# A change to a kernel

A Trainium2 kernel in Tile. Each change is traced through the code before it is run; then its result is given, and at the end why.

## The inputs

From the reference program:

~~~python
kernel_name = 'mk_gnn_resnorm_d1_gnn_160_9e9229'
def setup_inputs(seed: int = 0):
    np.random.seed(seed)
    _w = jnp.asarray
    def _rec_inputs():
        import jax
        import jax.numpy as jnp
        _gk = jax.random.key(seed)
        x = -1.686e-05 + 1 * jax.random.normal(jax.random.fold_in(_gk, 1), (50000, 160), jnp.float32)
        _s = jax.random.randint(jax.random.fold_in(_gk, 2), (800000,), 0, 50000, jnp.int32)
        _d = jax.random.randint(jax.random.fold_in(_gk, 3), (800000,), 0, 50000, jnp.int32)
        _loop = jnp.arange(50000, dtype=jnp.int32)
        src = jnp.concatenate([_s, _d, _loop])
        dst = jnp.concatenate([_d, _s, _loop])
        _o = jnp.argsort(dst, stable=True)
        src = src[_o]
        dst = dst[_o]
        edge_attr_4 = (-0.000107899 + 1.00008 * jax.random.normal(jax.random.fold_in(_gk, 11), (1650000, 4), jnp.float32))
        return x, src, dst, edge_attr_4
    x, src, dst, edge_attr_4 = _rec_inputs()
    def _L0_gnn_setup():
        import jax, jax.numpy as jnp
        import numpy as np
        N, E = (50000, 800000)
        MUL0, MUL1 = (64, 32)
        D = MUL0 + 3 * MUL1
        INV3 = float(1.0 / np.sqrt(3.0))
        INV6 = float(1.0 / np.sqrt(6.0))
        C0 = float(1.0 / np.sqrt(MUL0 + MUL1))
        C1 = float(np.sqrt(3.0 / (MUL0 + 2 * MUL1)))
        LIN_S = float(1.0 / np.sqrt(MUL0))
        LIN_V = float(1.0 / np.sqrt(MUL1))
        key = jax.random.key(seed)
        ks = jax.random.split(key, 10)
        x = jax.random.normal(ks[0], (N, D), dtype=jnp.float32)
        sh = jax.random.normal(ks[1], (E, 4), dtype=jnp.float32)
        edge_index = jax.random.randint(ks[2], (2, E), 0, N, dtype=jnp.int64)
        W1 = jax.random.normal(ks[3], (MUL0, MUL0), dtype=jnp.float32)
        W2 = jax.random.normal(ks[4], (MUL1, MUL0), dtype=jnp.float32)
        W3 = jax.random.normal(ks[5], (MUL0, MUL1), dtype=jnp.float32)
        W4 = jax.random.normal(ks[6], (MUL1, MUL1), dtype=jnp.float32)
        W5 = jax.random.normal(ks[7], (MUL1, MUL1), dtype=jnp.float32)
        Ws = jax.random.normal(ks[8], (MUL0, MUL0), dtype=jnp.float32)
        Wv = jax.random.normal(ks[9], (MUL1, MUL1), dtype=jnp.float32)
        return {'x': x, 'sh': sh, 'W1': W1, 'W2': W2, 'W3': W3, 'W4': W4, 'W5': W5, 'Ws': Ws, 'Wv': Wv, 'edge_index': edge_index}
    _L0_gnn_all = _L0_gnn_setup()
    _L0_gnn_in = {k: v for k, v in _L0_gnn_all.items() if k in ('W1', 'W2', 'W3', 'W4', 'W5', 'Ws', 'Wv', )}
    del _L0_gnn_all
    return {
        "x": x,
        "src": src,
        "dst": dst,
        "edge_attr_4": edge_attr_4,
        "L0_gnn_W1": _L0_gnn_in["W1"],
        "L0_gnn_W2": _L0_gnn_in["W2"],
        "L0_gnn_W3": _L0_gnn_in["W3"],
        "L0_gnn_W4": _L0_gnn_in["W4"],
        "L0_gnn_W5": _L0_gnn_in["W5"],
        "L0_gnn_Ws": _L0_gnn_in["Ws"],
        "L0_gnn_Wv": _L0_gnn_in["Wv"],
    }
~~~

## The kernel

This version passes the check below. Parts that the changes do not touch are left out, as marked.

~~~python
# ... lines 1 to 5 stand in the diff
from concourse._compat import with_exitstack
from concourse.bass import ds
# ... lines 8 to 13 stand in the diff
AX = mybir.AxisListType
ET = mybir.EngineType
PSUM = bass.MemoryType.PSUM
P = 128
MUL0, MUL1 = 64, 32
D = MUL0 + 3 * MUL1
NK = 4
EPS = 1e-5
HALF = 0.5
C0 = HALF / math.sqrt(MUL0 + MUL1)
C1 = HALF * math.sqrt(3.0 / (MUL0 + 2 * MUL1))
INV3 = 1.0 / math.sqrt(3.0)
INV6 = 1.0 / math.sqrt(6.0)
LIN_S = 1.0 / math.sqrt(MUL0)
LIN_V = 1.0 / math.sqrt(MUL1)
W = 32
# ... lines 30 to 37 stand in the diff
    nb = n_nodes // nblk
# ... lines 39 to 55 stand in the diff
    make_identity(nc, ident)
    eps_t = const.tile([P, 1], F32, name="eps_t")
    nc.gpsimd.memset(eps_t, EPS * HALF * HALF)
    slots = const.tile([P, P], F32, name="slots")
    nc.gpsimd.iota(slots, pattern=[[1, P]], base=0, channel_multiplier=0, allow_small_or_imprecise_dtypes=True)
    BWa = const.tile([P, NK, D], F32, name="BWa")
    BWb = const.tile([D - P, NK, D], F32, name="BWb")
    more = const.tile([1, 2], I32, name="more")
    src1 = src.rearrange("(e o) -> e o", o=1)
    xbytes = x.bitcast(U8).rearrange("n f -> (n f)")
    dst1 = dst.rearrange("(e o) -> e o", o=1)
    def weights(wp, psum):
        BV = wp.tile([MUL1, 3, NK, D], F32, name="BV")
        nc.vector.memset(BWa[0:MUL0], 0.0)
        nc.vector.memset(BV, 0.0)
        wsb = {}
        for name, w in (("W1", W1), ("W2", W2), ("W3", W3), ("W4", W4), ("W5", W5), ("Ws", Ws), ("Wv", Wv)):
            wsb[name] = wp.tile(list(w.shape), F32, name=name)
            nc.scalar.dma_start(wsb[name], w)
        def product(a, b):
            ra, ca = wsb[a].shape
            cb = wsb[b].shape[1]
            pt = psum.tile([ca, ra], F32, name="pt", tag="misc")
            nc.tensor.transpose(pt, wsb[a], ident[:ra, :ra])
            at = wp.tile([ca, ra], F32, name=f"{a}T")
            nc.vector.tensor_copy(at, pt)
            pp = psum.tile([ra, cb], F32, name="pp", tag="misc")
            nc.tensor.matmul(pp, at, wsb[b], start=True, stop=True)
            return pp
        def vec(rows, i):
            return rows[:, MUL0:D].rearrange("p (w i) -> p w i", i=3)[:, :, i]
        pp = product("W1", "Ws")
        nc.vector.tensor_scalar_mul(BWa[0:MUL0, 0, 0:MUL0], pp, C0 * LIN_S)
        pp = product("W3", "Wv")
        for i in range(3):
            nc.vector.tensor_scalar_mul(vec(BWa[0:MUL0, i + 1, :], i), pp, C1 * INV3 * LIN_V)
        pp = product("W2", "Ws")
        for l in range(3):
            nc.vector.tensor_scalar_mul(BV[:, l, l + 1, 0:MUL0], pp, C0 * INV3 * LIN_S)
        pp = product("W4", "Wv")
        for l in range(3):
            nc.vector.tensor_scalar_mul(vec(BV[:, l, 0, :], l), pp, C1 * INV3 * LIN_V)
        pp = product("W5", "Wv")
        for l in range(3):
            for j, i, sign in (((l + 1) % 3, (l + 2) % 3, 1.0), ((l + 2) % 3, (l + 1) % 3, -1.0)):
                nc.vector.tensor_scalar_mul(vec(BV[:, l, j + 1, :], i), pp, sign * C1 * INV6 * LIN_V)
        BVd = dram.tile([3 * MUL1, NK * D], F32, name="BVd")
        nc.scalar.dma_start(BVd.rearrange("(u l) o -> u (l o)", l=3), BV.rearrange("u l k o -> u (l k o)"))
        nc.scalar.dma_start(BWa[MUL0:P].rearrange("p k o -> p (k o)"), BVd[0:P - MUL0])
        nc.scalar.dma_start(BWb.rearrange("p k o -> p (k o)"), BVd[P - MUL0:3 * MUL1])
    def norm1(pool, ph, xt, n):
        y = pool.tile([P, D], F32, name="y")
        nc.vector.scalar_tensor_tensor(y[:n], ph, 0.0, xt, op0=ALU.max, op1=ALU.add)
        st = pool.tile([P, 6], F32, name="st")
        nc.vector.bn_stats(st[:n], y[:n])
        mv = pool.tile([P, 2], F32, name="mv")
        nc.vector.bn_aggr(mv[:n], st[:n])
        return y, mv
    def norm2(pool, mv, n):
# ... lines 115 to 182 stand in the diff
        def gather(placed, u, n, others):
            xg = rowp.tile([P, PG * G, D], F32, name="xg")
            for j in range(n - len(others)):
                nc.gpsimd.indirect_dma_start(
                    out=xg[:, j, :], out_offset=None, in_=x,
                    in_offset=bass.IndirectOffsetOnAxis(ap=placed[0][:, u + j:u + j + 1], axis=0))
            return [xg[:, j, :] for j in range(n - len(others))] + others
        def spread(placed, u, n):
            si, rel, pk = placed
            hot = op.tile([P, PG * G, W], F32, name="hot")
            nc.vector.tensor_tensor(hot[:, :n], slotsP[:, 0:W].unsqueeze(1).to_broadcast([P, n, W]),
                                    rel[:, u:u + n].unsqueeze(2).to_broadcast([P, n, W]), op=ALU.is_equal)
            ha = op.tile([P, PG * G, NK, W], F32, name="ha")
            nc.vector.tensor_tensor(ha[:, :n], hot[:, :n].unsqueeze(2).to_broadcast([P, n, NK, W]),
# ... lines 197 to 211 stand in the diff
            for f0, f1 in ((0, P), (P, D)):
                pt = psM.tile([P, QG, P], F32, name="pt", tag="misc")
                g = 0
                for A, n in pairs:
                    for i in range(n):
# ... lines 217 to 224 stand in the diff
            ph = psM.tile([P, D], F32, name="phc", tag="misc")
            i = 0
            for at, bw in zip(parts, (BWa, BWb)):
                for k in range(NK):
                    nc.tensor.matmul(ph[:ng * W], at[:, k, :ng].rearrange("f g w -> f (g w)"), bw[:, k, :],
# ... lines 230 to 236 stand in the diff
            return nb, slice(b * P, b * P + nb)
        def nodes(b):
# ... lines 239 to 266 stand in the diff
                if q >= len(pairs) or pairs[q][2] < PG:
                    break
                s, g, ng = pairs[q]
                u = (g - s * SG + ng) * G - 1 - len(helped.get(q, []))
                helped.setdefault(q, []).insert(0, (eng, h))
                for i, p in enumerate(at):
                    batches.setdefault(p, []).append((eng, h, q, s, u, i))
                first += period
        fetched = {}
        def fetch(p):
            for eng, h, q, s, u, i in batches.get(p, []):
# ... lines 278 to 321 stand in the diff
            placed[s] = place(raws.pop(s))
        raws, has = {}, {}
# ... lines 324 to 331 stand in the diff
            rows = gather(placed[s], (g - s * SG) * G, ng * G,
                          [fetched.pop((p, h)) for _, h in helped.get(p, [])])
# ... lines 334 to 347 stand in the diff
                f(*args)
        while later:
            for f, args in later.pop(min(later)):
# ... lines 351 to 371 stand in the diff
        return nc.values_load(more[0:1, i:i + 1], min_val=0, max_val=most,
                              skip_runtime_bounds_check_because="0 or the number of passes")
    JU = NU // P
    mm_d = dram.tile([2, NU], F32, name="mm_d")
    tab_d = dram.tile([2, NB], I32, name="tab_d")
    tab = const.tile([1, 2, NB], I32, name="tab")
    base = const.tile([P, NB], F32, name="base")
    CB = math.ceil(NB / P)
    while NB % CB:
        CB += 1
    PB = NB // CB
    SEG = JU * max(s for s in range(1, 17) if P % s == 0)
    once_more = flag(0, 1)
    with tc.tile_pool(name="up", bufs=1) as up, tc.tile_pool(name="us", bufs=2) as us, tc.For_i(0, once_more, 1):
        nc.gpsimd.iota(base, pattern=[[NBLK, NB]], base=0, channel_multiplier=0, allow_small_or_imprecise_dtypes=True)
# ... lines 387 to 394 left out
        nc.gpsimd.iota(lob, pattern=[[NBLK, CB]], base=0, channel_multiplier=NBLK * CB,
                       allow_small_or_imprecise_dtypes=True)
        nc.gpsimd.iota(hib, pattern=[[NBLK, CB]], base=NBLK, channel_multiplier=NBLK * CB,
                       allow_small_or_imprecise_dtypes=True)
        nseg = NU // SEG
        far = up.tile([PB, 2, CB, nseg], F32, name="far2")
# ... lines 401 to 409 left out
                hit = us.tile([PB, SEG], F32, name="hit")
                nc.vector.tensor_scalar(hit, seg[:, 1], lob[:, c:c + 1], None, op0=ALU.is_ge)
                nc.vector.scalar_tensor_tensor(hit, seg[:, 0], hib[:, c:c + 1], hit, op0=ALU.is_lt, op1=ALU.mult)
                at = us.tile([PB, 2, SEG], F32, name="at")
# ... lines 414 to 416 left out
        nc.vector.tensor_reduce(ends, far, axis=AX.X, op=ALU.max)
# ... lines 418 to 420 left out
        ti = up.tile([PB, 2, CB], I32, name="ti")
# ... lines 422 to 428 left out
    with tc.tile_pool(name="edges2", bufs=2) as ep, tc.tile_pool(name="ops2", bufs=2) as op, \
            tc.tile_pool(name="node2", bufs=1) as np_, tc.tile_pool(name="psA2", bufs=2, space=PSUM) as psA, \
            tc.tile_pool(name="psF2", bufs=1, space=PSUM) as psF:
        blocks = flag(1, NB)
        with tc.For_i(0, blocks, 1) as b:
# ... lines 434 to 467 left out
            for f0, f1 in ((0, P), (P, D)):
                pt = psF.tile([P, NK, P], F32, name="pt2")
                for k in range(NK):
                    nc.tensor.transpose(pt[:f1 - f0, k, :NBLK], acc[:, k, f0:f1], ident[:NBLK, :NBLK])
                at = np_.tile([f1 - f0, NK, NBLK], F32, name=f"ac{f0}")
                nc.scalar.copy(at, pt[:f1 - f0, :, :NBLK])
                parts.append(at)
            ph = psF.tile([NBLK, D], F32, name="ph2")
            i = 0
            for at, bw in zip(parts, (BWa, BWb)):
                for k in range(NK):
                    nc.tensor.matmul(ph, at[:, k, :], bw[:, k, :], start=i == 0, stop=i == 2 * NK - 1)
                    i += 1
            row = ds(b * NBLK, NBLK)
# ... lines 482 to 488 stand in the diff
    import concourse.bacc as bacc
    from concourse.bass_utils import run_bass_kernel_spmd
    x = np.ascontiguousarray(inputs["x"])
    src, dst, attr = (np.asarray(inputs[k]) for k in ("src", "dst", "edge_attr_4"))
    n_nodes, n_edges = x.shape[0], src.shape[0]
    pad = plan(n_nodes, n_edges)[4] * P - n_edges
    arrays = {
        "in_x": x,
        "in_src": np.concatenate([src, np.zeros(pad, src.dtype)]),
        "in_dst": np.concatenate([dst, np.full(pad, n_nodes, dst.dtype)]),
        "in_attr": np.concatenate([attr, np.zeros((pad, attr.shape[1]), attr.dtype)]),
# ... lines 500 to 510 left out
~~~

## The check

Each version is built for the chip and then run in the instruction-level simulator with its race detector on. The run must end, and the outputs must be finite and agree with the reference within bounds. A version can fail by a data race, a semaphore race, a deadlock, NaN or inf, wrong values, a read of memory that it has not written, or a refusal by the build. The simulator fills memory that was never written with NaN and refuses most reads of bytes that still belong to an earlier tile. Tile gives a tile its slot at its first write; tiles of one tag take their slots in the order in which the code first writes them, while other ready work may be reordered; a deadlock over slots is found when the kernel is built.

## Change 1, to the kernel above

~~~diff
--- before.py
+++ after.py
@@ -1,5 +1,6 @@
 import math
 from contextlib import ExitStack
+from functools import partial
 import concourse.bass as bass
 import concourse.tile as tile
 from concourse import mybir
@@ -8,6 +9,7 @@
 from concourse.masks import make_identity
 F32 = mybir.dt.float32
 I32 = mybir.dt.int32
+BF16 = mybir.dt.bfloat16
 U8 = mybir.dt.uint8
 AF = mybir.ActivationFunctionType
 ALU = mybir.AluOpType
@@ -30,8 +32,12 @@
 QG = P // W
 PG = 2
 SG = 20
-HELP = {ET.SP: 44, ET.Activation: 48}
-ROWS = 32
+HELP = {}
+HEAD = 40
+RP = 120
+RS = 12
+KM = 31
+ROWS = {ET.SP: 32, ET.Activation: 16}
 def plan(n_nodes, n_edges):
     nblk = 125
     assert n_nodes % nblk == 0
@@ -39,17 +45,25 @@
     again = 9
     per_unit = P * n_nodes / n_edges
     group = max(g for g in range(1, 17)
-                if g == 1 or g * per_unit + 1 + 5 * math.sqrt(g * per_unit * per_unit / P) <= W)
-    ngroups = math.ceil(math.ceil(n_edges / P) / group)
-    units = P * math.ceil(max(math.ceil(n_edges / P) + again - 1, QG * math.ceil(ngroups / QG) * group) / P)
-    return nblk, nb, again, group, units, ngroups
+                if g == 1 or (g + 0.2) * per_unit + 1 + 5 * math.sqrt(g * per_unit * per_unit / P) <= W)
+    head = math.ceil(min(HEAD, n_edges / (group * P)) / SG) * SG
+    eh = head * group * P
+    row = group * P + math.floor(per_unit * group * (1 - n_nodes / n_edges))
+    assert row * n_nodes / n_edges + 5 * math.sqrt(row * n_nodes / n_edges / 16) < KM
+    far = math.ceil(6 * math.sqrt(n_edges) / 2 * n_nodes / n_edges) + 2
+    rows = math.ceil((n_edges - eh) / row) + 2
+    ngroups = math.ceil((n_edges - n_nodes + eh * n_nodes / n_edges + far) / (group * P))
+    assert eh + (rows - 1) * row - n_nodes + eh * n_nodes / n_edges - far >= ngroups * group * P
+    units = P * math.ceil(max(math.ceil(n_edges / P) + again - 1, math.ceil((eh + rows * row + 1) / P)) / P)
+    return nblk, nb, again, group, units, ngroups, row, head, rows, far
 @with_exitstack
 def tile_gnn_resnorm(ctx: ExitStack, tc: tile.TileContext, x, src, dst, attr, W1, W2, W3, W4, W5, Ws, Wv, out, n_edges):
     nc = tc.nc
     N = x.shape[0]
-    NBLK, NB, GA, G, NU, NG = plan(N, n_edges)
+    NBLK, NB, GA, G, NU, NG, L, NH, NR, FAR = plan(N, n_edges)
     NCH = math.ceil(NG / QG)
-    NGP = NCH * QG
+    EH = NH * G * P
+    degree = n_edges / N
     const = ctx.enter_context(tc.tile_pool(name="const", bufs=1))
     dram = ctx.enter_context(tc.tile_pool(name="dram", bufs=1, space=bass.MemoryType.DRAM))
     ident = const.tile([P, P], F32, name="ident")
@@ -115,68 +129,98 @@
         rstd = pool.tile([P, 1], F32, name="rstd")
         nc.scalar.activation(rstd[:n], mv[:n, 1:2], AF.Sqrt, bias=eps_t[:n])
         return rstd
-    def norm3(pool, y, mv, rstd, n, row):
+    def norm3(pool, y, mv, rstd, n):
         nc.vector.reciprocal(rstd[:n], rstd[:n])
         o = pool.tile([P, D], F32, name="o")
         nc.vector.tensor_scalar(o[:n], y[:n], mv[:n, 0:1], rstd[:n], op0=ALU.subtract, op1=ALU.mult)
-        nc.scalar.dma_start(out[row, :], o[:n])
-    step = QG * G * P * N / n_edges
-    off = 6 * math.sqrt(n_edges) / 2 * N / n_edges + W
+        return o
+    def near(c):
+        p = c * QG * G * P
+        return p / degree if p <= EH else EH / degree + (p - EH) / (degree - 1)
+    step = QG * G * P / (degree - 1)
+    off = 1.1 * FAR + W
     low, high = -off, step + W + off
     nblocks = math.ceil(N / P)
     of_block = []
     for b in range(nblocks):
         of_block.append([c for c in range(NCH)
-                         if c * step + low - 1 < (b + 1) * P and c * step + high + 1 > b * P])
+                         if near(c) + low - 1 < (b + 1) * P and near(c) + high + 1 > b * P])
     after = [[b for b in range(nblocks) if of_block[b][-1] == c] for c in range(NCH)]
     alive = max(bs[-1] - bs[0] for bs in of_block) + 1
     NSC = math.ceil(NG / SG)
     with tc.tile_pool(name="once", bufs=1) as once, tc.tile_pool(name="raw", bufs=2) as rawp, \
-            tc.tile_pool(name="idx", bufs=2) as idxp, tc.tile_pool(name="rows", bufs=8) as rowp, \
-            tc.tile_pool(name="far", bufs=3) as farp, \
+            tc.tile_pool(name="idx", bufs=2) as idxp, tc.tile_pool(name="rows", bufs=6) as rowp, \
+            tc.tile_pool(name="far", bufs=3) as farp, tc.tile_pool(name="pack", bufs=1) as packp, \
             tc.tile_pool(name="ops", bufs=3) as op, tc.tile_pool(name="sums", bufs=4) as sump, \
-            tc.tile_pool(name="hp", bufs=alive + 4) as hpp, tc.tile_pool(name="node", bufs=4) as np_, \
+            tc.tile_pool(name="hp", bufs=alive + 4) as hpp, tc.tile_pool(name="node", bufs=3) as np_, \
             tc.tile_pool(name="psC", bufs=1, space=PSUM) as psC, tc.tile_pool(name="psK", bufs=2, space=PSUM) as psK, \
-            tc.tile_pool(name="psI", bufs=1, space=PSUM) as psI, tc.tile_pool(name="psA", bufs=2, space=PSUM) as psA, \
+            tc.tile_pool(name="psP", bufs=1, space=PSUM) as psP, tc.tile_pool(name="psA", bufs=2, space=PSUM) as psA, \
             tc.tile_pool(name="psM", bufs=2, space=PSUM) as psM:
         extremes = once.tile([P, 2, NSC], F32, name="extremes")
-        baseB = once.tile([P, NGP], F32, name="baseB")
+        baseB = once.tile([P, NCH * QG], F32, name="baseB")
         rowid = once.tile([P, NCH], F32, name="rowid")
-        slotsP = psC.tile([P, P], F32, name="slotsP")
+        bank = psC.tile([P, 4, P], F32, name="bank")
+        slotsP = bank[:, 0, :]
         nc.vector.tensor_copy(slotsP, slots)
+        dq = nc.sync
         offsets = {}
+        evict = nc.vector.tensor_copy if ET.Activation in HELP else nc.scalar.copy
         def load(s):
-            n = (min(NG, (s + 1) * SG) - s * SG) * G
-            u0 = s * SG * G
-            e = slice(u0 * P, (u0 + n) * P)
+            g0 = s * SG
+            n = (min(NG, g0 + SG) - g0) * G
+            if g0 >= NH:
+                p0 = g0 * G * P - EH
+                r6 = rawp.tile([P, P, 2 + NK], F32, name="r6")
+                dq.dma_start(r6[:n].rearrange("u p c -> u (p c)"),
+                             edges[0, p0 * (2 + NK):(p0 + n * P) * (2 + NK)].rearrange("(u q) -> u q", u=n))
+                return s, n, None, r6[:n, :, 0], r6[:n, :, 1], r6[:n, :, 2:]
+            e = slice(g0 * G * P, (g0 * G + n) * P)
             ri = rawp.tile([P, 2, P], I32, name="ri")
             ra = rawp.tile([P, P, NK], F32, name="ra")
-            nc.sync.dma_start(ri[:n, 0, :], src1[e].rearrange("(u p) o -> u (p o)", p=P))
-            nc.sync.dma_start(ri[:n, 1, :], dst1[e].rearrange("(u p) o -> u (p o)", p=P))
-            nc.sync.dma_start(ra[:n].rearrange("u p k -> u (p k)"), attr[e].rearrange("(u p) k -> u (p k)", p=P))
-            return s, n, ri, ra
+            dq.dma_start(ri[:n, 0, :], src1[e].rearrange("(u p) o -> u (p o)", p=P))
+            dq.dma_start(ri[:n, 1, :], dst1[e].rearrange("(u p) o -> u (p o)", p=P))
+            dq.dma_start(ra[:n].rearrange("u p k -> u (p k)"), attr[e].rearrange("(u p) k -> u (p k)", p=P))
+            return s, n, ri, None, None, ra[:n]
         def cast(loaded):
-            s, n, ri, ra = loaded
-            rf = rawp.tile([P, 2, P], F32, name="rf")
-            nc.scalar.copy(rf[:n], ri[:n])
-            ro = rawp.tile([P, P], I32, name="ro")
-            nc.scalar.mul(ro[:n], ri[:n, 0, :], 4.0 * D)
-            offsets[s] = ro
-            return s, n, rf, ra
+            s, n, ri, sf, df, af = loaded
+            if ri is not None:
+                rf = rawp.tile([P, 2, P], F32, name="rf")
+                nc.scalar.copy(rf[:n], ri[:n])
+                sf, df = rf[:n, 0, :], rf[:n, 1, :]
+            if HELP:
+                ro = rawp.tile([P, P], I32, name="ro")
+                nc.scalar.mul(ro[:n], sf, 4.0 * D)
+                offsets[s] = ro
+            return s, n, sf, df, af
         def place(cast_):
-            s, n, rf, ra = cast_
-            pi = psI.tile([P, 2, P], F32, name="pi")
-            for i in range(2):
-                nc.tensor.transpose(pi[:, i, :n], rf[:n, i, :], ident[:n, :n])
+            s, n, sf, df, af = cast_
+            ng = n // G
+            first = idxp.tile([P, SG], F32, name="first")
+            nc.vector.tensor_scalar(first[:n], starts[:n], df[:, 0:1], None, op0=ALU.mult)
+            nc.tensor.matmul(bank[:, 3, :ng], ones[:n], first[:n, :ng], start=True, stop=True)
+            gs = slice(s * SG, s * SG + ng)
+            nc.vector.tensor_scalar(baseB[:, gs], bank[:, 3, :ng], float(N - 1), None, op0=ALU.min)
+            for g in range(QG):
+                r = slice(g * W, (g + 1) * W)
+                for c0, c1, h in ((s * SG // QG, (s * SG + ng) // QG, g),
+                                  ((s * SG + ng) // QG, math.ceil((s * SG + ng) / QG), min(g, ng % QG - 1))):
+                    if c0 < c1:
+                        nc.vector.tensor_scalar(rowid[r, c0:c1],
+                                                baseB[r, c0 * QG:c1 * QG].rearrange("p (c g) -> p c g", g=QG)[:, :, h],
+                                                pidx[r], float(-g * W), op0=ALU.add, op1=ALU.add)
+            pi = bank[:, 1:3, :]
+            nc.tensor.transpose(pi[:, 0, :n], sf, ident[:n, :n])
+            nc.tensor.transpose(pi[:, 1, :n], df, ident[:n, :n])
             pk = psK.tile([P, NK, P], F32, name="pk")
             for k in range(NK):
-                nc.tensor.transpose(pk[:, k, :n], ra[:n, :, k], ident[:n, :n])
+                nc.tensor.transpose(pk[:, k, :n], af[:, :, k], ident[:n, :n])
             si = idxp.tile([P, P], I32, name="si")
-            nc.vector.tensor_copy(si[:, :n], pi[:, 0, :n])
+            nc.vector.tensor_scalar(si[:, :n], pi[:, 0, :n], 0.0, float(N - 1), op0=ALU.max, op1=ALU.min)
             rel = idxp.tile([P, P], F32, name="rel")
-            nc.vector.tensor_tensor(
+            nc.vector.scalar_tensor_tensor(
                 rel[:, :n].rearrange("p (g j) -> p g j", j=G), pi[:, 1, :n].rearrange("p (g j) -> p g j", j=G),
-                baseB[:, s * SG:s * SG + n // G].unsqueeze(2).to_broadcast([P, n // G, G]), op=ALU.subtract)
+                float(N - 1), baseB[:, gs].unsqueeze(2).to_broadcast([P, ng, G]),
+                op0=ALU.min, op1=ALU.subtract)
             nc.vector.tensor_reduce(extremes[:, 0, s:s + 1], rel[:, :n], axis=AX.X, op=ALU.min)
             nc.vector.tensor_reduce(extremes[:, 1, s:s + 1], rel[:, :n], axis=AX.X, op=ALU.max)
             return si, rel, pk
@@ -197,15 +241,193 @@
                                     pk[:, :, u:u + n].rearrange("p k u -> p u k").unsqueeze(3)
                                     .to_broadcast([P, n, NK, W]), op=ALU.mult)
             return ha
-        def group_sums(rows, ha):
+        def group_sums(p, rows, ha):
+            s, g0, ng = pairs[p]
             ps = psA.tile([P, PG, D], F32, name="ps")
             for j, xr in enumerate(rows):
                 nc.tensor.matmul(ps[:, j // G, :], ha[:, j].rearrange("p k w -> p (k w)"), xr,
                                  start=j % G == 0, stop=j % G == G - 1)
-            ng = len(rows) // G
             A = sump.tile([P, PG, D], F32, name="A")
-            nc.vector.tensor_copy(A[:, :ng], ps[:, :ng])
+            evict(A[:, :ng], ps[:, :ng])
             return A, ng
+        halves = ((0, L // 2), (L // 2, L))
+        C = 2 + NK
+        npacks = math.ceil(NR / RP)
+        real = math.ceil((n_edges - EH) / L)
+        late = 6 * math.sqrt(L) + 2 * degree
+        early = -6 * math.sqrt(L)
+        def row_start(r):
+            lo, hi = (math.floor(r * L * (1 - 1 / degree)) - 2 * FAR - 2, math.ceil(r * L * (1 - 1 / degree)) + 2 * FAR + 2)
+            return (max(lo, 0), hi if r else 0), (max(math.floor((EH + r * L) / degree) - FAR - 2, 0),
+                                                  math.ceil((EH + r * L) / degree) + FAR + 2)
+        edges = dram.tile([1, (row_start(NR - 1)[0][1] + L) * C], F32, name="edges")
+        selves = dram.tile([1, (row_start(NR - 1)[1][1] + W) * NK], F32, name="selves")
+        edge_bytes = edges.bitcast(U8).rearrange("o f -> (o f)")
+        self_bytes = selves.bitcast(U8).rearrange("o f -> (o f)")
+        rows_stored = [0]
+        def row_table():
+            NT = npacks * RP
+            ti = once.tile([1, NT], I32, name="ti")
+            at = once.tile([1, NT], F32, name="at")
+            node = once.tile([1, NT], F32, name="node")
+            nc.vector.memset(ti, 0)
+            with nc.allow_non_contiguous_dma(reason="one number of each row"):
+                dq.dma_start(ti[:, :NR], dst[EH:EH + NR * L].rearrange("(o r e) -> o r e", o=1, e=L)[:, :, 0])
+            nc.gpsimd.iota(at, pattern=[[L, NT]], base=0, channel_multiplier=0, allow_small_or_imprecise_dtypes=True)
+            most, least = math.ceil(EH / degree) + FAR, max(math.floor(EH / degree) - FAR, 0)
+            nc.vector.tensor_scalar(node, ti, float(N), float(-most), op0=ALU.min, op1=ALU.add)
+            nc.vector.scalar_tensor_tensor(node, at, 1 / degree, node, op0=ALU.mult, op1=ALU.min)
+            nc.vector.tensor_scalar(node, node, float(most - least), None, op0=ALU.add)
+            nc.vector.scalar_tensor_tensor(node, at, 1 / degree, node, op0=ALU.mult, op1=ALU.max)
+            nc.vector.tensor_scalar(node, node, float(least), None, op0=ALU.add)
+            nc.vector.scalar_tensor_tensor(at, at, node[:, 0:1], node, op0=ALU.add, op1=ALU.subtract)
+            nc.vector.tensor_scalar(moved, ti, float(N), None, op0=ALU.min)
+            nc.vector.tensor_tensor(moved[:, :NR], moved[:, :NR], node[:, :NR], op=ALU.subtract)
+            nc.vector.tensor_reduce(strayed[0:1, 0:1], moved[:, :NR], axis=AX.X, op=ALU.min)
+            nc.vector.tensor_reduce(strayed[0:1, 1:2], moved[:, :NR], axis=AX.X, op=ALU.max)
+            by_round = "o (c i j) -> o c j i"
+            nc.vector.tensor_scalar(ti.rearrange("o (c j i) -> o c j i", c=npacks, j=RS),
+                                    at.rearrange(by_round, c=npacks, j=RS), float(4 * C), None, op0=ALU.mult)
+            nodes_at = moved.bitcast(I32)
+            nc.vector.tensor_scalar(nodes_at.rearrange("o (c j i) -> o c j i", c=npacks, j=RS),
+                                    node.rearrange(by_round, c=npacks, j=RS), float(4 * NK), None, op0=ALU.mult)
+            return ti, nodes_at
+        def pack(c):
+            r0 = c * RP
+            n = min(RP, NR - r0)
+            e0 = EH + r0 * L
+            e = slice(e0, e0 + n * L)
+            steps, T = [], {}
+            def read():
+                T["pri"] = pri = packp.tile([P, 2, L + 1], I32, name="pri")
+                T["pra"] = pra = packp.tile([P, L, NK], F32, name="pra")
+                dq.dma_start(pri[:n, 0, :L], src1[e].rearrange("(r e) o -> r (e o)", e=L))
+                dq.dma_start(pri[:n, 1, :L], dst1[e].rearrange("(r e) o -> r (e o)", e=L))
+                dq.dma_start(pri[:n, 1, L:], dst1[e0 + L:e0 + L + n * L].rearrange("(r e) o -> r (e o)", e=L)[:, 0:1])
+                dq.dma_start(pra[:n].rearrange("r e k -> r (e k)"), attr[e].rearrange("(r e) k -> r (e k)", e=L))
+            def begin():
+                T["rows"] = rows = packp.tile([P, L + 1, C], F32, name="prow")
+                nc.scalar.copy(rows[:n, :L, 0], T["pri"][:n, 0, :L])
+                nc.scalar.copy(rows[:n, :, 1], T["pri"][:n, 1, :])
+                nc.scalar.copy(rows[:n, :L, 2:], T["pra"][:n])
+                T["marks"] = psP.tile([P, 512], F32, name="marks")
+                T["cum"] = packp.tile([P, L + 1], F32, name="cum")
+                T["far"] = packp.tile([P, L], I32, name="pfar")
+                T["less"] = packp.tile([P, L], I32, name="less")
+                T["hit"] = packp.tile([P, L - L // 2], F32, name="hit")
+                T["mine"] = packp.tile([P, 2, W, NK], F32, name="mine")
+                T["waste"] = packp.tile([P, L], BF16, name="waste")
+                nc.vector.memset(T["mine"], 0.0)
+                nc.vector.memset(T["cum"][:, 0:1], 0.0)
+            steps += [read, None, None, None, begin]
+            def count(h, a, e):
+                rows, m, cum, hit = T["rows"], T["marks"][:n], T["cum"], T["hit"]
+                q = slice(0, e - a)
+                nc.scalar.copy(m[:, q], T["pri"][:n, 0, a:e])
+                nc.vector.tensor_tensor(hit[:n, q], m[:, q], rows[:n, a:e, 1], op=ALU.is_equal)
+                nc.vector.tensor_tensor(m[:, q], m[:, q], rows[:n, a + 1:e + 1, 1], op=ALU.not_equal)
+                nc.vector.tensor_tensor(m[:, q], m[:, q], hit[:n, q], op=ALU.mult)
+                nc.vector.tensor_tensor_scan(cum[:n, a + 1:e + 1], m[:, q], limit[:n].to_broadcast([n, e - a]),
+                                             cum[:n, a:a + 1], op0=ALU.add, op1=ALU.min)
+            def mark(h, a, e):
+                rows, m, cum, far = T["rows"], T["marks"][:n], T["cum"], T["far"]
+                q = slice(0, e - a)
+                nc.vector.scalar_tensor_tensor(m[:, q], cum[:n, a:e], float(KM), m[:, q], op0=ALU.is_lt, op1=ALU.mult)
+                nc.vector.scalar_tensor_tensor(far[:n, a:e], m[:, q], 0.0, cum[:n, a + 1:e + 1],
+                                               op0=ALU.is_equal, op1=ALU.mult)
+                nc.vector.tensor_tensor(m[:, q], m[:, q], cum[:n, a + 1:e + 1], op=ALU.mult)
+            def examine(h, a, e):
+                rows, m, wk = T["rows"], T["marks"][:n], T["hit"]
+                q = slice(0, e - a)
+                col = slice(2 * c + h, 2 * c + h + 1)
+                nc.vector.scalar_tensor_tensor(wk[:n, q], rows[:n, a:e, 1], rows[:n, 0, 1:2], m[:, q],
+                                               op0=ALU.subtract, op1=ALU.subtract)
+                nc.vector.scalar_tensor_tensor(wk[:n, q], wk[:n, q], 1.0, m[:, q], op0=ALU.add, op1=ALU.mult)
+                nc.vector.tensor_reduce(packed[:n, 0, col], wk[:n, q], axis=AX.X, op=ALU.min)
+                nc.vector.tensor_reduce(packed[:n, 1, col], wk[:n, q], axis=AX.X, op=ALU.max)
+            def where(h, a, e):
+                m, wk = T["marks"][:n], T["hit"]
+                q = slice(0, e - a)
+                col = slice(2 * c + h, 2 * c + h + 1)
+                nc.vector.scalar_tensor_tensor(wk[:n, q], m[:, q], -degree, place_[:n, a:e], op0=ALU.mult, op1=ALU.add)
+                nc.vector.scalar_tensor_tensor(wk[:n, q], m[:, q], 0.0, wk[:n, q], op0=ALU.is_gt, op1=ALU.mult)
+                nc.vector.tensor_reduce(packed[:n, 2, col], wk[:n, q], axis=AX.X, op=ALU.min)
+                nc.vector.tensor_reduce(packed[:n, 3, col], wk[:n, q], axis=AX.X, op=ALU.max)
+            def collect(h, a, e, w, w0, w1):
+                for k in range(NK):
+                    nc.vector.scalar_tensor_tensor(T["waste"][:n, w0:w1], T["marks"][:n, w0 - a:w1 - a], float(w + 1),
+                                                   T["pra"][:n, w0:w1, k], op0=ALU.is_equal, op1=ALU.mult,
+                                                   accum_out=T["mine"][:n, h, w, k:k + 1])
+            for h, (a, e_) in enumerate(halves):
+                steps += [partial(f, h, a, e_) for f in (count, mark, examine, where)]
+                for w in range(KM):
+                    w0 = max(a, math.floor(degree * w + early))
+                    w1 = min(e_, math.ceil(degree * w + late) + 1)
+                    if w0 < w1:
+                        steps.append(partial(collect, h, a, e_, w, w0, w1))
+            def close():
+                rows, cum = T["rows"], T["cum"]
+                nc.vector.scalar_tensor_tensor(counts[:n, 0, c:c + 1], cum[:n, L:L + 1], rows[:n, 0, 1:2], rows[:n, L, 1:2],
+                                               op0=ALU.add, op1=ALU.subtract)
+                f = max(0, min(n, real - 1 - r0))
+                if f:
+                    nc.vector.tensor_copy(counts[:f, 1, c:c + 1], cum[:f, L:L + 1])
+                mine = T["mine"].rearrange("p h w k -> p h (w k)")
+                nc.vector.tensor_tensor(mine[:n, 0], mine[:n, 0], mine[:n, 1], op=ALU.add)
+            steps.append(close)
+            def shift(b):
+                d = 1 << b
+                rows, far, less, m = T["rows"], T["far"], T["less"], T["marks"]
+                mi = m[:n].bitcast(I32)
+                for a, e in halves:
+                    e = min(e, L - d)
+                    q, r = slice(0, e - a), slice(d, e + d - a)
+                    nc.vector.tensor_scalar(mi[:, 0:e + d - a], far[:n, a:e + d], d, None, op0=ALU.bitwise_and)
+                    if d * 2 <= KM:
+                        nc.vector.tensor_tensor(less[:n, a:e + d], far[:n, a:e + d], mi[:, 0:e + d - a],
+                                                op=ALU.subtract)
+                        nc.vector.copy_predicated(far[:n, a:e], mi[:, q], none[:n].to_broadcast([n, e - a]))
+                        nc.vector.copy_predicated(far[:n, a:e], mi[:, r], less[:n, a + d:e + d])
+                        yield
+                    nc.vector.copy_predicated(rows[:n, a:e], mi[:, r].unsqueeze(2).to_broadcast([n, e - a, C]),
+                                              rows[:n, a + d:e + d])
+                    yield
+            for b in range(KM.bit_length()):
+                g = shift(b)
+                steps += [partial(next, g, None)] * (4 if 2 << b <= KM else 2)
+            steps += [None, None]
+            def store(head, j):
+                m = len(range(j, n, RS))
+                if not m:
+                    return
+                i0 = r0 + j * (RP // RS)
+                _, at = nc.values_load_multi_w_load_instructions(
+                    row_at[0:1, i0:i0 + m], engines=[ET.SP], min_val=0, max_val=row_start(NR - 1)[0][1] * 4 * C,
+                    skip_runtime_bounds_check_because="held within bounds")
+                _, node = nc.values_load_multi_w_load_instructions(
+                    node_at[0:1, i0:i0 + m], engines=[ET.SP], min_val=0, max_val=row_start(NR - 1)[1][1] * 4 * NK,
+                    skip_runtime_bounds_check_because="held within bounds")
+                for i in range(m):
+                    p = j + i * RS
+                    (lo, hi), (nlo, nhi) = row_start(r0 + p)
+                    v = nc.s_assert_within(at[i], lo * 4 * C, hi * 4 * C,
+                                           skip_runtime_bounds_check_because="held within bounds")
+                    e = slice(0, W) if head else slice(W, L)
+                    put(edge_bytes, v, e, C, T["rows"][p:p + 1, e, :])
+                    if r0 + p < real:
+                        v = nc.s_assert_within(node[i], nlo * 4 * NK, nhi * 4 * NK,
+                                               skip_runtime_bounds_check_because="held within bounds")
+                        e = slice(0, W // 2) if head else slice(W // 2, W)
+                        put(self_bytes, v, e, NK, T["mine"][p:p + 1, 0, e, :])
+            def put(mem, at, e, width, what):
+                size = (e.stop - e.start) * width * 4
+                dq.dma_start(mem[e.start * width * 4:][ds(at, size)].rearrange("(o f) -> o f", o=1),
+                             what.bitcast(U8).rearrange("p e c -> p (e c)"))
+            def stored():
+                rows_stored[0] = r0 + n
+            for head in (False, True):
+                steps += [partial(store, head, j) for j in range(RS)]
+            return steps + [stored]
         def turn(pairs):
             ng = sum(n for _, n in pairs)
             parts = []
@@ -217,8 +439,8 @@
                         nc.tensor.transpose(pt[:f1 - f0, g, :], A[:, i, f0:f1], ident)
                         g += 1
                 at = sump.tile([f1 - f0, NK, QG, W], F32, name=f"at{f0}")
-                nc.vector.tensor_copy(at[:, :, :ng].rearrange("f k g w -> f g k w"),
-                                      pt[:f1 - f0, :ng].rearrange("f g (k w) -> f g k w", w=W))
+                evict(at[:, :, :ng].rearrange("f k g w -> f g k w"),
+                      pt[:f1 - f0, :ng].rearrange("f g (k w) -> f g k w", w=W))
                 parts.append(at)
             return parts, ng
         def apply_weights(parts, ng):
@@ -230,7 +452,7 @@
                                      start=i == 0, stop=i == 2 * NK - 1)
                     i += 1
             hp = hpp.tile([P, D], F32, name="hp")
-            nc.vector.tensor_copy(hp[:ng * W], ph[:ng * W])
+            evict(hp[:ng * W], ph[:ng * W])
             return hp, ng * W
         def rows_of(b):
             nb = min(P, N - b * P)
@@ -239,28 +461,53 @@
             nb, row = rows_of(b)
             cs = of_block[b]
             xt = np_.tile([P, D], F32, name="xt")
-            nc.sync.dma_start(xt[:nb], x[row, :])
+            dq.dma_start(xt[:nb], x[row, :])
+            assert rows_stored[0] == NR or row_start(rows_stored[0])[1][0] >= row.stop
+            sa = np_.tile([P, NK], F32, name="sa")
+            dq.dma_start(sa[:nb], selves[0, row.start * NK:row.stop * NK].rearrange("(n k) -> n k", k=NK))
             rr = np_.tile([P, alive], F32, name="rr")
             nc.vector.tensor_scalar(rr[:, :len(cs)], rowid[:, cs[0]:cs[-1] + 1], float(-b * P), None, op0=ALU.add)
             hot2 = np_.tile([P, alive, P], F32, name="hot2")
             nc.vector.tensor_tensor(hot2[:, :len(cs)], slotsP.unsqueeze(1).to_broadcast([P, len(cs), P]),
                                     rr[:, :len(cs)].unsqueeze(2).to_broadcast([P, len(cs), P]), op=ALU.is_equal)
-            return xt, hot2
-        def block(b, xt, hot2):
+            return xt, sa, hot2
+        def own(b, xt, sa, hot2):
+            nb, row = rows_of(b)
+            pt = psM.tile([P, 2, P], F32, name="ptx", tag="misc")
+            xT = np_.tile([P, 2, P], F32, name="xT")
+            for i, (f0, f1) in enumerate(((0, P), (P, D))):
+                nc.tensor.transpose(pt[:f1 - f0, i, :nb], xt[:nb, f0:f1], ident[:nb, :nb])
+                evict(xT[:f1 - f0, i, :nb], pt[:f1 - f0, i, :nb])
+            t = np_.tile([P, D], F32, name="t")
+            for h in range(NK // 2):
+                y = psM.tile([P, 2, D], F32, name="yx", tag="misc")
+                ks = slice(2 * h, 2 * h + 2)
+                nc.tensor.matmul(y[:nb], xT[:, 0, :nb], BWa[:, ks, :], start=True, stop=False)
+                nc.tensor.matmul(y[:nb], xT[:D - P, 1, :nb], BWb[:, ks, :], start=False, stop=True)
+                for i in range(2):
+                    k = 2 * h + i
+                    if k == 0:
+                        nc.vector.tensor_scalar(t[:nb], y[:nb, i], sa[:nb, 0:1], None, op0=ALU.mult)
+                    else:
+                        nc.vector.scalar_tensor_tensor(t[:nb], y[:nb, i], sa[:nb, k:k + 1], t[:nb],
+                                                       op0=ALU.mult, op1=ALU.add)
+            return xt, t, hot2
+        def block(b, xt, t, hot2):
             nb, row = rows_of(b)
             cs = of_block[b]
             ph = psM.tile([P, D], F32, name="phb", tag="misc")
             for i, c in enumerate(cs):
                 hp, r = hps[c]
                 nc.tensor.matmul(ph[:nb], hot2[:r, i, :nb], hp[:r], start=i == 0, stop=i == len(cs) - 1)
+            nc.vector.tensor_tensor(ph[:nb], ph[:nb], t[:nb], op=ALU.add)
             return norm1(np_, ph[:nb], xt[:nb], nb)
         queues = {ET.SP: nc.sync, ET.Activation: nc.scalar}
         pairs = [(s, g, min(PG, NG - g, (s + 1) * SG - g)) for s in range(NSC)
                  for g in range(s * SG, min(NG, (s + 1) * SG), PG)]
-        nbatch = P // ROWS
         batches, helped = {}, {}
         for h, (eng, period) in enumerate(HELP.items()):
             first = PG * G + h * period // 2
+            nbatch = P // ROWS[eng]
             while True:
                 at = [int(first + i * period / nbatch) // (PG * G) for i in range(nbatch)]
                 q = at[-1] + 2
@@ -278,44 +525,64 @@
                 if i == 0:
                     fetched[q, h] = farp.tile([P, D], F32, name=f"xr{h}")
                 xr = fetched[q, h]
+                nr = ROWS[eng]
                 _, at = nc.values_load_multi_w_load_instructions(
-                    offsets[s][u:u + 1, i * ROWS:(i + 1) * ROWS], engines=[eng], min_val=0, max_val=(N - 1) * 4 * D,
+                    offsets[s][u:u + 1, i * nr:(i + 1) * nr], engines=[eng], min_val=0, max_val=(N - 1) * 4 * D,
                     skip_runtime_bounds_check_because="an offset of a row of x")
                 for j, v in enumerate(at):
-                    r = i * ROWS + j
+                    r = i * nr + j
                     queues[eng].dma_start(xr[r:r + 1, :].bitcast(U8),
                                           xbytes[ds(v, 4 * D)].rearrange("(o f) -> o f", o=1))
-        raw = cast(load(0))
-        base_d = dram.tile([NGP, 1], I32, name="base_d")
-        with nc.allow_non_contiguous_dma(reason="one number of each group"):
-            nc.sync.dma_start(base_d, dst1[0:NGP * G * P].rearrange("(g e) o -> g (e o)", e=G * P)[:, 0:1])
-        baseI = once.tile([P, NGP], I32, name="baseI")
-        nc.sync.dma_start(baseI, base_d.rearrange("g o -> o g").to_broadcast([P, NGP]))
-        nc.scalar.copy(baseB, baseI)
+        ones = once.tile([P, P], F32, name="ones")
+        nc.vector.memset(ones, 1.0)
+        starts = once.tile([P, SG], F32, name="starts")
+        nc.gpsimd.iota(starts, pattern=[[G, SG]], base=0, channel_multiplier=-1, allow_small_or_imprecise_dtypes=True)
+        nc.vector.tensor_scalar(starts, starts, 0.0, None, op0=ALU.is_equal)
         pidx = once.tile([P, 1], F32, name="pidx")
         nc.gpsimd.iota(pidx, pattern=[[0, 1]], base=0, channel_multiplier=1, allow_small_or_imprecise_dtypes=True)
-        for g in range(QG):
-            r = slice(g * W, (g + 1) * W)
-            nc.vector.tensor_scalar(rowid[r], baseB[r].rearrange("p (c g) -> p c g", g=QG)[:, :, g],
-                                    pidx[r], float(-g * W), op0=ALU.add, op1=ALU.add)
+        placed = {0: place(cast(load(0)))}
+        strayed = once.tile([P, 2], F32, name="strayed")
+        nc.vector.memset(strayed, 0.0)
+        moved = once.tile([1, npacks * RP], F32, name="moved")
+        row_at, node_at = row_table()
+        limit = once.tile([P, 1], F32, name="limit")
+        nc.vector.memset(limit, float(KM))
+        place_ = once.tile([P, L], F32, name="place")
+        nc.gpsimd.iota(place_, pattern=[[1, L]], base=0, channel_multiplier=0, allow_small_or_imprecise_dtypes=True)
+        nc.vector.tensor_scalar(place_, place_, degree, None, op0=ALU.add)
+        none = once.tile([P, 1], I32, name="none")
+        nc.vector.memset(none, 0)
+        packed = once.tile([P, 4, 2 * npacks], F32, name="packed")
+        counts = once.tile([P, 2, npacks], F32, name="counts")
+        nc.vector.memset(packed, 0.0)
+        nc.vector.memset(counts[:, 0], 0.0)
+        nc.vector.memset(counts[:, 1], float(W))
+        nz = math.ceil((row_start(0)[1][1] + W) / P)
+        zeros = once.tile([P, nz * NK], F32, name="zeros")
+        nc.vector.memset(zeros, 0.0)
+        dq.dma_start(selves[0, 0:P * nz * NK].rearrange("(p f) -> p f", p=P), zeros)
         weights(once, psM)
-        placed = {0: place(raw)}
         later = {}
         def after_pair(p, f, *args):
             later.setdefault(p, []).append((f, args))
-        hps, parts, of_nodes, resid, rstds = {}, {}, {}, {}, {}
+        hps, parts, of_nodes, resid, rstds, outs = {}, {}, {}, {}, {}, {}
         def do_turn(c, sums):
             parts[c] = turn(sums)
         def do_weights(c):
             hps[c] = apply_weights(*parts.pop(c))
             for b in after[c]:
                 of_nodes[b] = nodes(b)
+        def do_own(b):
+            of_nodes[b] = own(b, *of_nodes.pop(b))
         def do_block(b):
             resid[b] = block(b, *of_nodes.pop(b))
         def do_root(b):
             rstds[b] = norm2(np_, resid[b][1], rows_of(b)[0])
         def do_store(b):
-            norm3(np_, *resid.pop(b), rstds.pop(b), *rows_of(b))
+            outs[b] = norm3(np_, *resid.pop(b), rstds.pop(b), rows_of(b)[0])
+        def do_send(b):
+            nb, row = rows_of(b)
+            dq.dma_start(out[row, :], outs.pop(b)[:nb])
         def do_cast(s):
             raws[s] = cast(raws[s])
         def do_place(s):
@@ -324,8 +591,17 @@
         sums, c = [], 0
         has[0] = spread(placed[0], 0, pairs[0][2] * G)
         per = SG // PG
+        packs, due = [], []
+        for i in range(npacks):
+            first = next(s for s in range(NH // SG, NSC)
+                         if min(NG, (s + 1) * SG) * G * P - EH > row_start(i * RP)[0][0])
+            due.append((first - 1) * per - 1)
+            packs.append(pack(i))
+        done, began = 0, 0
         for p, (s, g, ng) in enumerate(pairs):
             if p % per == 0 and s + 1 < NSC:
+                end = min(NG, (s + 2) * SG) * G * P - EH
+                assert end <= 0 or rows_stored[0] == NR or end <= row_start(rows_stored[0])[0][0]
                 raws[s + 1] = load(s + 1)
                 after_pair(p + 1, do_cast, s + 1)
                 after_pair(p + 4, do_place, s + 1)
@@ -334,14 +610,25 @@
             if p + 1 < len(pairs):
                 s1, g1, ng1 = pairs[p + 1]
                 has[p + 1] = spread(placed[s1], (g1 - s1 * SG) * G, ng1 * G)
-            sums.append(group_sums(rows, has.pop(p)))
+            sums.append(group_sums(p, rows, has.pop(p)))
             fetch(p)
+            if packs:
+                todo = math.ceil(len(packs[0]) * min(1, (p + 1 - began) / max(1, due[0] - began)))
+                for step in packs[0][done:todo]:
+                    if step:
+                        step()
+                done = todo
+                if done == len(packs[0]):
+                    packs.pop(0), due.pop(0)
+                    done, began = 0, p + 1
             if (g + ng) % QG == 0 or g + ng == NG:
                 after_pair(p + 1, do_turn, c, sums)
                 for b in after[c]:
+                    after_pair(p + 3, do_own, b)
                     after_pair(p + 4, do_block, b)
                     after_pair(p + 5, do_root, b)
                     after_pair(p + 6, do_store, b)
+                    after_pair(p + 7, do_send, b)
                 after_pair(p + 2, do_weights, c)
                 sums, c = [], c + 1
             for f, args in later.pop(p, []):
@@ -351,21 +638,32 @@
                 f(*args)
         far = once.tile([P, NCH], F32, name="far")
         nc.gpsimd.iota(far, pattern=[[1, NCH]], base=0, channel_multiplier=0, allow_small_or_imprecise_dtypes=True)
-        nc.vector.scalar_tensor_tensor(far, far, -step, rowid, op0=ALU.mult, op1=ALU.add)
-        worst = once.tile([P, 4], F32, name="worst")
-        nc.vector.tensor_reduce(worst[:, 0:1], extremes[:, 0], axis=AX.X, op=ALU.min)
-        nc.vector.tensor_reduce(worst[:, 1:2], extremes[:, 1], axis=AX.X, op=ALU.max)
-        nc.vector.tensor_reduce(worst[:, 2:3], far, axis=AX.X, op=ALU.min)
-        nc.vector.tensor_reduce(worst[:, 3:4], far, axis=AX.X, op=ALU.max)
-        wrong = once.tile([P, 4], F32, name="wrong")
-        for i, (limit, cmp) in enumerate(((0.0, ALU.is_lt), (W - 1.0, ALU.is_gt), (low, ALU.is_lt), (high, ALU.is_gt))):
+        for c0, c1 in ((0, NH // QG), (NH // QG, NCH)):
+            if c0 < c1:
+                each = near(c0 + 1) - near(c0)
+                nc.vector.tensor_scalar(far[:, c0:c1], far[:, c0:c1], -each, c0 * each - near(c0),
+                                        op0=ALU.mult, op1=ALU.add)
+        nc.vector.tensor_tensor(far, far, rowid, op=ALU.add)
+        worst = once.tile([P, 13], F32, name="worst")
+        limits = []
+        for what, op, limit, cmp in (
+                (extremes[:, 0], ALU.min, 0.0, ALU.is_lt), (extremes[:, 1], ALU.max, W - 1.0, ALU.is_gt),
+                (packed[:, 0], ALU.min, 0.0, ALU.is_lt), (packed[:, 1], ALU.max, 0.0, ALU.is_gt),
+                (packed[:, 2], ALU.min, early, ALU.is_lt), (packed[:, 3], ALU.max, late, ALU.is_gt),
+                (counts[:, 0], ALU.min, 0.0, ALU.is_lt), (counts[:, 0], ALU.max, 0.0, ALU.is_gt),
+                (counts[:, 1], ALU.min, W / 2, ALU.is_lt),
+                (strayed, ALU.min, 0.0, ALU.is_lt), (strayed, ALU.max, 0.0, ALU.is_gt),
+                (far, ALU.min, low, ALU.is_lt), (far, ALU.max, high, ALU.is_gt)):
+            i = len(limits)
+            nc.vector.tensor_reduce(worst[:, i:i + 1], what, axis=AX.X, op=op)
+            limits.append((limit, cmp))
+        wrong = once.tile([P, 13], F32, name="wrong")
+        for i, (limit, cmp) in enumerate(limits):
             nc.vector.tensor_scalar(wrong[:, i:i + 1], worst[:, i:i + 1], float(limit), None, op0=cmp)
         bad = once.tile([P, 1], F32, name="bad")
         nc.vector.tensor_reduce(bad, wrong, axis=AX.X, op=ALU.max)
-        ones = once.tile([P, 1], F32, name="ones")
-        nc.vector.memset(ones, 1.0)
         pb = psM.tile([1, 1], F32, name="pb", tag="misc")
-        nc.tensor.matmul(pb, bad, ones, start=True, stop=True)
+        nc.tensor.matmul(pb, bad, ones[:, 0:1], start=True, stop=True)
         nc.vector.tensor_scalar(more[:, 0:1], pb, 1.0, None, op0=ALU.min)
         nc.vector.tensor_scalar(more[:, 1:2], pb, 1.0, float(NB), op0=ALU.min, op1=ALU.mult)
     def flag(i, most):
@@ -482,7 +780,8 @@
             xt = np_.tile([NBLK, D], F32, name="xt2")
             nc.scalar.dma_start(xt, x[row, :])
             y, mv = norm1(np_, ph, xt, NBLK)
-            norm3(np_, y, mv, norm2(np_, mv, NBLK), NBLK, row)
+            o = norm3(np_, y, mv, norm2(np_, mv, NBLK), NBLK)
+            nc.scalar.dma_start(out[row, :], o[:NBLK])
 _WEIGHTS = ["L0_gnn_W1", "L0_gnn_W2", "L0_gnn_W3", "L0_gnn_W4", "L0_gnn_W5", "L0_gnn_Ws", "L0_gnn_Wv"]
 def kernel(**inputs):
     import numpy as np
~~~

### Trace

1. The hunks, in order.
- Imports: `partial`, `BF16`.
- Constants: `HELP = {}`, `HEAD`, `RP = 120`, `RS = 12`, `KM = 31`; `ROWS` becomes a dict.
- `plan` returns `row, head, rows, far` and gains two asserts.
- `norm3` returns `o`; `near`, `step`, `off` resize `of_block` and `alive`.
- Pools: `rows` 6, `node` 3, new `pack`; `psI` replaced by `psP`; `slotsP` and `pi` move into one PSUM tile `bank`.
- `load`, `cast`, `place`: read packed DRAM `edges`; `baseB` comes from a matmul into `bank[:, 3]`; `rowid` is written per supergroup.
- `evict` replaces vector copies; new `row_table`, `pack`, `store`, `put`, DRAM `edges`, `selves`.
- `nodes` loads `sa`; new `own`; `block` adds `t` into `ph`.
- Setup tiles, pack scheduling, `do_own`, `do_send`, 13 checks, fallback store.

2. Numbers. N = 50000, E = 1650000, degree 33, per_unit 3.879. For g = 5: 20.2 + 1 + 3.8 = 25; g = 6: 24.05 + 1 + 4.2 = 29.2; g = 7: 27.9 + 1 + 4.5 = 33.5 > 32. So G = 6. NH = 40, EH = 30720, L = 768 + floor(22.57) = 790. The first assert gives 23.94 + 6.1 = 30.06 < 31. FAR = 117 + 2 = 119. NR = ceil(2049.7) + 2 = 2052, real = 2050. NG = ceil(1601050/768) = 2085. The second assert gives 30720 + 1620290 − 50000 + 931 − 119 = 1601822 ≥ 1601280. NU = 128·101 = 12928 units, or 1654784 edges, above the last read at 1651800. NCH = 522, NSC = 105, npacks = 18, NT = 2160. Both asserts hold.

3. PSUM banks. `bank` is 4·128·4 = 2048 B, one bank. psK 2, psP 1, psA 2 (1280 B each), psM 2. The total is 8. `yx` is 320 fp32 columns, inside one bank. The `start=True` matmul into `bank[:, 3]` clears bits and not data (the Trainium skill, "PSUM — Partial Sum Buffer"), so `slotsP` survives. Each new vector op takes at most one PSUM tensor input. `marks` holds e + d − a ≤ 395 + 16 columns, which fits.

4. Does SBUF still fit? Bytes per partition:
- pack: pri 6328, pra 12640, prow 18984, cum 3164, pfar 3160, less 3160, hit 1580, mine 1024, waste 1580: 51.6 K.
- rows: 6·7680 = 46080.
- ops: 3·(1536 + 6144) = 23040.
- sums: 4·(1280 + 2048 + 2048) = 21504.
- raw: 2·(3072 + 1024 + 2048 + 1024) = 14336.
- idx: about 2.2 K.
- once: ti, at, node, moved 4·8640 = 34560; baseB 8352; rowid and far 2·2088; place 3160; extremes 840; ones 512; small tiles 1.5 K; BV 7680; weight tiles about 2.5 K: 63.3 K.
- const: 512 + 512 + 2·2560, about 6.2 K.
- hp: off = 162.9, step = 96, span 162.9 + 290.9 + 2 + 128 = 584, so 6 or 7 chunks and alive = 7: 11·640 = 7040.
- node: 3·(640·4 + 3584 + 1024 + about 250) = 22.2 K.

5. In bytes: 51620 + 46080 + 23040 + 21504 + 14336 + 2208 + 63300 + 6200 + 7040 + 22200 ≈ 257500. The Trainium skill ("SBUF — State Buffer") gives 224 KiB = 229376 B active and about 208 KiB = 212992 B usable. A one-partition tile still reserves its bytes on all partitions; even with the four `[1, NT]` tiles dropped the total is 222900, above the usable size. The total is rechecked below, because it decides the result.

6. Recheck against the passing code. Before: rows 8·7680 = 61440, ops 23040, sums 21504, raw 2·(1024·2 + 2048 + 512) = 9216, idx 2048, far 3·2·640 = 3840, once 8352·2 + 4304 + 864 + 10200 = 32100, const 6200, hp about 7000, node 4·(1920 + 3584 + 200) = 22800. That sums to about 189000, which fits, in line with a passing kernel. The change frees 15360 (rows), 3840 (far) and 8352 (baseI), together 27550. It adds 51620 (pack), 34560 (row tables), 5100 (raw) and 5200 (place, ones, packed and others), together 96500. The net gain is 69000, so 258000 again. All these pools are open at the same time, and each tag owns `bufs` slots of its largest tile. `far`, `hit` and `at` in different pools share nothing. The `once` tiles have distinct names with `bufs=1`. The sum exceeds even the full 224 KiB by about 28 KB, so allocation cannot succeed. One value is left out: whether line 29 fixes G otherwise; `G` is unpacked from `plan`, which is printed, so 6 stands.

7. Remaining places, should space be found. Slots of tag `xt`, `bufs=3`: `nodes(b)` writes at p + 2 and `block` frees at p + 4. One chunk ends every 2 pairs and carries 0 or 1 blocks (96 nodes against 128), so at most 2 are live in the steady state. On the last chunk several blocks end together: blocks with rows above near(521) − 163. near(521) = 931 + (521·3072 − 30720)/32 = 49987. The test `near(c) + low − 1 < (b+1)·128` gives 49823 < (b+1)·128, so b = 389 and 390. Two blocks against 3 slots, plus one older block, fits. `o` lives from p + 6 to p + 7 and is freed in time.

8. Overlapping stores into `edges`. Row r writes 790 entries at its offset, and row r + 1 starts about 24 entries before that end. The tail `W:L` of row r therefore overlaps the head `0:W` of row r + 1. Tails are issued before heads on one queue. The Trainium skill ("DMA: Bandwidth & Descriptors") states that DMAs on one queue are not ordered in their writes. Order then rests on Tile's dependency tracking of `edges`, given the register offsets bounded by `s_assert_within`. Those bounds span ±240 entries, so neighbouring rows overlap in range. How Tile treats this is not printed; a race here stays possible, and only at run time.

9. Unwritten reads. `moved` is written whole by `tensor_scalar(moved, ti, …)` after `memset(ti, 0)`. `selves` gets zeros over rows 0 to 1151, since nz = ceil((931 + 121 + 32)/128) = 9; these cover the head nodes. `baseB` columns 2085 to 2087 are never written. The last chunk reads `h = min(g, 5 % 4 − 1) = 0`, column 2084, which is written. `mine` is memset before `collect`. In `shift`, `less[a+d:e+d]` is written just before its read.

10. New operand forms. `copy_predicated` with overlapping `rows` in and out, a BF16 `waste` with `accum_out`, an int immediate under `bitwise_and`, and the one-column DMA into `pri[:n, 1, L:]` outside `allow_non_contiguous_dma` could each draw a builder check. Any such check would also be a refusal at build.

11. Weighing. The space sum of steps 4 to 6, about 258 KB against 213 KB usable, holds on every schedule and is met at build, ahead of the possible race of step 8. The operand doubts of step 10 point to the same class. The forecast is a refusal by the build for lack of SBUF space.

Verdict before the run: the build refuses it (chance of passing: 6 in 100).

### Result

The version was refused by the build.

~~~text
ValueError: Not enough space for pool "sums" with 21 kb per partition, max_allocated=0 in MemoryType.SB. There was 1.5625 kb per partition left
  Pool allocated at kernel.py:154
  line 807, in kernel: tile_gnn_resnorm(tc, *args, out, n_edges)
~~~

## Trying a fix

Steps 4 to 6 found this overrun. Of roughly 208 KiB usable, the pools opened before "sums" leave 1.5625 KB; its 4·(1280 + 2048 + 2048) B are the message's 21 kb, and "hp" and "node" still follow. About 49,000 B must go.

~~~diff
--- before.py
+++ after.py
@@ -149,8 +149,8 @@
     alive = max(bs[-1] - bs[0] for bs in of_block) + 1
     NSC = math.ceil(NG / SG)
-    with tc.tile_pool(name="once", bufs=1) as once, tc.tile_pool(name="raw", bufs=2) as rawp, \
-            tc.tile_pool(name="idx", bufs=2) as idxp, tc.tile_pool(name="rows", bufs=6) as rowp, \
+    with tc.tile_pool(name="once", bufs=1) as once, tc.tile_pool(name="raw", bufs=1) as rawp, \
+            tc.tile_pool(name="idx", bufs=2) as idxp, tc.tile_pool(name="rows", bufs=3) as rowp, \
             tc.tile_pool(name="far", bufs=3) as farp, tc.tile_pool(name="pack", bufs=1) as packp, \
-            tc.tile_pool(name="ops", bufs=3) as op, tc.tile_pool(name="sums", bufs=4) as sump, \
+            tc.tile_pool(name="ops", bufs=2) as op, tc.tile_pool(name="sums", bufs=4) as sump, \
             tc.tile_pool(name="hp", bufs=alive + 4) as hpp, tc.tile_pool(name="node", bufs=3) as np_, \
             tc.tile_pool(name="psC", bufs=1, space=PSUM) as psC, tc.tile_pool(name="psK", bufs=2, space=PSUM) as psK, \
@@ -269,6 +269,6 @@
             NT = npacks * RP
             ti = once.tile([1, NT], I32, name="ti")
-            at = once.tile([1, NT], F32, name="at")
-            node = once.tile([1, NT], F32, name="node")
+            at = packp.tile([1, NT], F32, name="at", tag="prow")
+            node = packp.tile([1, NT], F32, name="node", tag="pra")
             nc.vector.memset(ti, 0)
             with nc.allow_non_contiguous_dma(reason="one number of each row"):
@@ -301,5 +301,5 @@
             def read():
                 T["pri"] = pri = packp.tile([P, 2, L + 1], I32, name="pri")
-                T["pra"] = pra = packp.tile([P, L, NK], F32, name="pra")
+                T["pra"] = pra = packp.tile([P, L, NK], F32, name="pra", tag="pra")
                 dq.dma_start(pri[:n, 0, :L], src1[e].rearrange("(r e) o -> r (e o)", e=L))
                 dq.dma_start(pri[:n, 1, :L], dst1[e].rearrange("(r e) o -> r (e o)", e=L))
@@ -307,5 +307,5 @@
                 dq.dma_start(pra[:n].rearrange("r e k -> r (e k)"), attr[e].rearrange("(r e) k -> r (e k)", e=L))
             def begin():
-                T["rows"] = rows = packp.tile([P, L + 1, C], F32, name="prow")
+                T["rows"] = rows = packp.tile([P, L + 1, C], F32, name="prow", tag="prow")
                 nc.scalar.copy(rows[:n, :L, 0], T["pri"][:n, 0, :L])
                 nc.scalar.copy(rows[:n, :, 1], T["pri"][:n, 1, :])
~~~

Recounted demand is about 261,800 B. The patch frees 17,280 (`at`, `node`), 23,040 (rows), 7,680 (ops) and 7,168 (raw), leaving about 206,600 B. Both table temporaries die before the first pack writes their slots; two `ha` tiles and one raw load suffice, so no slot deadlock is expected. The build stopped early, so operand refusals or a race over `edges` may still be hidden. Chance of passing: 66 in 100.

The patched version passed the check.

The run confirms that the 55,168 B the patch frees, against about 49,000 B needed, are enough, and that three `xg` tiles, two `ha` tiles and one raw load cause no deadlock; the patched version was not run on a chip. The patch cures the fault for the check. It gives up buffering in `rows`, `ops` and `raw`. No hunk was tested alone. `BV` (7680 B), dead after `weights`, is another place to mend.

## Why change 1 failed

The rule is that SBUF pools open at the same time must fit together in one partition, each tag counted `bufs` times. The usable size comes from the skill page cited in step 5. Before the change nothing but this sum protected these lines: there was no `pack` pool and there were no `[1, NT]` tables, so the deeper `rows` and `node` pools still fitted.

On a chip. The build refuses this version, so no program exists and nothing reaches a chip.

The trace in hindsight. Step 5 decided it, by the right cause.

False steps:
- Step 4, "const … about 6.2 K", omits `tab` (3200 B) and `base` (1600 B); with tiles rounded up to 32 B, `const` is 11008 B. The total of steps 5 and 6 is 261760, not "257500", and the excess over 224 KiB is 32 KB, not "about 28 KB".
- Step 6, "8352 (baseI)": the old NGP was 2152, giving 8608 B for `baseI` and for `baseB`. The step also repeats step 4's low figure for `const`.
- Step 6 sizes the old `hp` and `node` with `alive` = 7. The old span is 148.8 + 273.9 + 2 + 128 = 552.6 nodes at 93.1 per chunk, so `alive` was 6, `hp` 6400 B and `hot2` 3072 B, not "about 7000" and 3584.
- Step 6 calls line 29 "left out"; it is the printed `W = 32`.

The overlapping stores of step 8 and all the operand forms of step 10, the one-column DMA into `pri[:n, 1, L:]` included, stand unchanged in the patched version, so the builder and the simulator accept them here. Step 8 rested on unprinted Tile tracking.

To carry over. When a change adds a pool or long `[1, N]` tables beside pools that stay open for the whole main loop, add `bufs` times the largest tile of every tag against about 208 KiB per partition. Include tiles that later code puts in a long-lived pool such as `const`.
